# A change to a kernel

A Trainium2 kernel in raw Bass. Each change is traced through the code before it is run; then its result is given, and at the end why.

## The inputs

From the reference program:

~~~python
kernel_name = 'mk_prb_d1_jaxref_r4_a6d52a'
~~~

The reference program's inputs, by name, type and shape:

~~~text
L0_attn_x: float32 [1, 4096, 256]
L0_attn_Wq: float32 [256, 256]
L0_attn_bq: float32 [256]
L0_attn_Wk: float32 [256, 256]
L0_attn_bk: float32 [256]
L0_attn_Wv: float32 [256, 256]
L0_attn_bv: float32 [256]
L0_attn_Wo: float32 [256, 256]
L0_attn_bo: float32 [256]
L0_attn_gamma: float32 [256]
L0_attn_beta: float32 [256]
L0_attn_W1: float32 [256, 1024]
L0_attn_b1: float32 [1024]
L0_attn_W2: float32 [1024, 256]
L0_attn_b2: float32 [256]
L0_ffn_gate_w: float32 [8, 256]
L0_ffn_gate_b: float32 [8]
L0_ffn_up_w: float32 [8, 816, 256]
L0_ffn_up_b: float32 [8, 816]
L0_ffn_gp_w: float32 [8, 816, 256]
L0_ffn_gp_b: float32 [8, 816]
L0_ffn_down_w: float32 [8, 256, 816]
L0_ffn_down_b: float32 [8, 256]
~~~

## The kernel

This version passes the check below. Parts that the changes do not touch are left out, as marked.

~~~python
import concourse.bass as bass
from concourse import mybir
from collections import namedtuple
from contextlib import ExitStack
import numpy as np
F32, F32R = mybir.dt.float32, mybir.dt.float32r
I32, U32 = mybir.dt.int32, mybir.dt.uint32
ALU, ACT, AX = mybir.AluOpType, mybir.ActivationFunctionType, mybir.AxisListType
ds = bass.ds
P = 128
S, D, H, DH, WIN = 4096, 256, 8, 32, 64
KC = D // P
F1 = 4 * D
FC1 = F1 // P
E, F = 8, 816
NT = S // P
GT = 4
FILLS = 6
GN = GT * P
NG = S // GN
WT = GT + 1
WN = WT * P
# ... lines 23 to 25 left out
BT = 2 * P
NF = 2 * S // BT
NS = (2 * S + E * (P - 1)) // P - 2 * NF
NB = NF + NS
SLOTS = NF * BT + NS * P
NE = 26
SMALLS = [*range(NE + 1, NB, 2), NB - 1]
WHOLES = [b for b in range(NB) if b not in SMALLS]
ROW_OF = {b: n * BT for n, b in enumerate(WHOLES)} | {b: NF * BT + n * P for n, b in enumerate(SMALLS)}
assert len(SMALLS) == NS and WHOLES[0:NE + 1] == [*range(NE + 1)]
REC = D + 2
FCH = 7
FR = F - (FCH - 1) * P
GRW = WIN + FR
# ... lines 40 to 46 stand in the diff
BIW = 2 * FCH
EPS = 1e-5
SCALE = float(DH) ** -0.5
FAR = 1e30
C_ID, C_TRI, C_ONE, C_REV, C_TOK, C_BLK = 0, P, 2 * P, 3 * P, 3 * P + E, 3 * P + E + NT
C_EPS = C_BLK + NB
# ... lines 53 to 56 left out
def constants():
# ... lines 58 to 66 left out
    c[:, C_REV:C_REV + E] = E - np.arange(E)
    c[:, C_TOK:C_TOK + NT] = np.arange(P)[:, None] + P * np.arange(NT)[None, :]
    for part in (WHOLES, SMALLS):
# ... lines 70 to 73 left out
V = [f"V{j}" for j in range(WT)]
# ... lines 75 to 80 left out
SEGMENTS = dict(lead=LEAD, first=FIRST, mid=TURN, last=LAST, tail=TAIL)
assert all(len(uses) % 2 == 0 for uses in SEGMENTS.values())
Turn = namedtuple("Turn", "seg g f")
LEADING, OPENING, CLOSING, TRAILING = Turn("lead", 0, 0), Turn("first", 0, 0), Turn("last", NG - 1, NG - 2), Turn("tail", NG, NG - 1)
def uses_before(turn, count):
# ... lines 86 to 88 left out
    if turn.seg == "first":
        return lead
    if turn.seg == "tail":
# ... lines 92 to 101 left out
def turned_rows(turn, n):
    return 1 - n, t_count(1 - n, turn.g * GT + GT, 1 if turn.seg == "last" else 2, turn)
# ... lines 104 to 109 left out
def program(nc, x, wq, wk, wv, wo, w1, w2, gate, rows, cols, gu_rec, dw_rec, bi_rec, const, out):
    xt_dram = nc.dram_tensor("xt_dram", (KC, P, PADROWS), F32, kind="Internal").ap().rearrange("k p s -> p k s")
    xs_dram = nc.dram_tensor("xs_dram", (SLOTS, REC), F32, kind="Internal").ap()
    with ExitStack() as ctx:
        def sems(names):
            return [ctx.enter_context(nc.semaphore(n)) for n in names.split()]
        def phase():
            stack = ExitStack()
            def tile(name, shape, dtype=F32):
                return stack.enter_context(nc.sbuf_tensor(name, [P, *shape] if isinstance(shape, list) else shape, dtype))
# ... lines 120 to 122 left out
        whole, tile = phase()
        ctx.enter_context(whole)
# ... lines 125 to 127 left out
        blk_e = tile("blk_e", (1, 2 * NB), I32)
        dense, tile = phase()
        wq_s, wk_s, wv_s = (tile(n, [2, KC, D], F32R) for n in ("wq_s", "wk_s", "wv_s"))
        xwin = tile("xwin", [KC, WN])
        xw_h, xw_l = (tile(n, [KC, WN], F32R) for n in ("xw_h", "xw_l"))
        k = tile("k", [KC, WN])
# ... lines 134 to 140 left out
        gb_b = tile("gb_b", [E])
# ... lines 142 to 149 left out
        v = tile("v", [WT, H, DH])
# ... lines 151 to 153 left out
        first, tile = phase()
# ... lines 155 to 162 left out
        rt = [tile(f"rt{n}", [NT, E]) for n in range(12)]
        r1 = [tile(f"r1_{n}", [NT]) for n in range(10)]
        r8 = [tile(f"r8_{n}", [E]) for n in range(18)]
        r8i = [tile(f"r8i_{n}", [E], I32) for n in range(3)]
        rb, fold = tile("rb", [NB, E]), tile("fold", [NT, E])
        rbs, new = tile("rbs", [NB]), tile("new", [NB])
        xg_b = tile("xg_b", [GH, GT, D])
        first.close()
# ... lines 171 to 178 left out
        x2t_h, x2t_l = (tile(n, [KC, GN], F32R) for n in ("x2t_h", "x2t_l"))
        h1 = tile("h1", [2, GN])
        h_h, h_l = (tile(n, [FC1, GN], F32R) for n in ("h_h", "h_l"))
# ... lines 182 to 193 stand in the diff
        xt_h, xt_l = (tile(n, [2, KC, BT], F32R) for n in ("xt_h", "xt_l"))
        ht = tile("ht", [2, 2, FCH, BT], F32R)
        ys = tile("ys", [2, 2, D])
# ... lines 197 to 221 left out
        gu_loaded, dw_loaded, bi_loaded, xr_loaded = (sems(f"{n}_0 {n}_1") for n in ("gu_loaded", "dw_loaded", "bi_loaded", "xr_loaded"))
        gu_hi, gu_hi_act, gu_split, dw_hi, dw_split, dw_split_pool = sems("gu_hi gu_hi_act gu_split dw_hi dw_split dw_split_pool")
        silu_warm, last_split = sems("silu_warm last_split")
        ct_full, ct_hi, ct_split = sems("ct_full ct_hi ct_split")
        gu_full, gs_ready, z_ready, hf_ready, hhi_ready, h_split, pad_high = sems("gu_full gs_ready z_ready hf_ready hhi_ready h_split pad_high")
# ... lines 227 to 231 left out
        DENSE = [(wq, wq_s, KC, D), (wk, wk_s, KC, D), (wv, wv_s, KC, D), (w1, w1_s, KC, F1), (w2, w2_s, FC1, D)]
# ... lines 233 to 260 left out
        def before(b, c):
            n = FCH * b + (c - 2 if 3 <= c < FCH - 1 else c - 3 if c < 3 else 0)
            return None if isinstance(b, int) and n <= 0 else n
        def settle(eng):
            eng.sem_inc(passed[eng.engine])
        def through(b, p, n):
            return (b - p) * (n // 2) + n
        def blocks_of(eng, body):
# ... lines 269 to 271 left out
                body(i * 2 + 2, 0)
                body(i * 2 + 3, 1)
            for b in range(NE - 2, NB):
# ... lines 275 to 288 stand in the diff
            turn(OPENING)
            with eng.Fori(0, NG - 2) as f:
                turn(Turn("mid", f + 1, f))
# ... lines 292 to 294 left out
        def _(sp):
# ... lines 296 to 302 left out
            def load_small():
                sp.wait_ge(gate_zero, 1)
                sp.dma_start(gate_s[:, :, 0:E], gate).then_inc(small_loaded, 16)
                sp.dma_start(gb_b[:, :], rows[4:5, 0:E].to_broadcast([P, E])).then_inc(small_loaded, 16)
# ... lines 307 to 313 left out
            def fill(n):
                tiles = SLOTS // P
                first, last = n * tiles // FILLS, (n + 1) * tiles // FILLS
                sp.dma_start(xs_dram.rearrange("(n p) c -> p n c", p=P)[:, first:last, :],
                             across(zrec[:, :], [P, last - first, REC])).then_inc(xs_filled, 16)
            def load_group(g):
                sp.dma_start(xwin[:, :, :], xt_dram[:, :, ds(g * GN, WN)]).then_inc(win_loaded, 16)
            def store_out(g):
                sp.dma_start(out_g[ds(g, 1)].rearrange("o p t d -> p (o t) d"), xn[:, ds(g * GT, GT), :]).then_inc(out_stored, 16)
            def load_residual(g):
                sp.dma_start(xres[:, :, :], x_g[ds(g, 1)].rearrange("o p t d -> p (o t) d")).then_inc(xres_loaded, 16)
# ... lines 325 to 345 left out
            def load_record(dst, records, b, loaded):
                e = sp.value_load(blk_e[0:1, ds(b, 1)], min_val=0, max_val=E - 1)
                new = sp.value_load(blk_e[0:1, ds(b + NB, 1)], min_val=0, max_val=1)
                sp.dma_start(dst, records[ds(e, 1)].rearrange("o p w -> p (o w)"), cond=new).then_inc(loaded, 16)
            def load_gu(b, p, wait=True):
# ... lines 351 to 361 stand in the diff
                    settle(sp)
                    sp.wait_ge(y_kept, (b - 1) * 2)
                    settle(sp)
                if tiles_of(b) == 2:
                    sp.dma_start(xr[:, p], xs_dram[ds(ROW_OF[b] if isinstance(b, int) else b * BT, BT), :].rearrange("(t p) c -> p t c", p=P)).then_inc(xr_loaded[p], 16)
                else:
                    sp.dma_start(xr[:, p, 0], xs_dram[ds(ROW_OF[b], P), :]).then_inc(xr_loaded[p], 16)
            def load_dw(b, p, wait=True):
                if wait:
                    sp.wait_ge(dw_split, (b - 1) * DV)
                    settle(sp)
                    sp.wait_ge(dw_split_pool, (b - 1) * (FCH - DV))
# ... lines 374 to 382 stand in the diff
                settle(sp)
                load_record(bias[:, p], bi_rec, b, bi_loaded[p])
            def turn(at):
# ... lines 386 to 401 left out
            for b in range(2):
                load_gu(b, b, False)
# ... lines 404 to 411 left out
            b, n = m_use(f"F{FC1 - 1}", CLOSING)
            sp.wait_ge(m_full[b], n + 1)
            load_dw(0, 0, False)
# ... lines 415 to 423 stand in the diff
                load_gu(b, p)
                load_dw(b - 1, 1 - p)
                load_rows_of(b, p)
# ... lines 427 to 430 left out
            for b in range(NE - 1, NB):
                load_block(b, b % 2)
            load_dw(NB - 1, (NB - 1) % 2)
            for p in range(2):
                sp.wait_ge(y_sent[p], sent_by(NB, p))
            sp.wait_ge(out_stored, 16 * NG)
        @block.gpsimd
        def _(pool):
            def load_dense(n):
                src, _, chunks, width = DENSE[n]
# ... lines 441 to 444 left out
                pool.dma_start(raw_dense(n).rearrange("p (c n) -> p c n", c=chunks),
# ... lines 446 to 450 left out
            def split_window(g, cs):
                pool.wait_ge(win_loaded, g * 16)
                settle(pool)
                nc.gpsimd.tensor_copy(xw_h[:, :, cs], xwin[:, :, cs]).then_inc(xw_hi, 1)
                pool.wait_ge(xw_hi, g + 1)
                nc.gpsimd.tensor_tensor(xw_l[:, :, cs], xwin[:, :, cs], xw_h[:, :, cs].bitcast(F32), ALU.subtract).then_inc(xw_split, 1)
            def split_first_window():
# ... lines 458 to 460 left out
                for g, to, of in ((0, slice(WIN, WIN + GN), slice(0, GN)), (1, slice(WIN + GN, WN), slice(0, WIN))):
                    wait_copied(pool, g + 1)
                    for k in range(KC):
                        nc.gpsimd.tensor_copy(xw_h[:, k, to], xt[:, g, k, of]).then_inc(first_hi, 1)
                    pool.wait_ge(first_hi, g * KC + KC)
                    for k in range(KC):
                        ins = nc.gpsimd.tensor_tensor(xw_l[:, k, to], xt[:, g, k, of], xw_h[:, k, to].bitcast(F32), ALU.subtract)
# ... lines 468 to 470 left out
            def split_dense(n):
                _, dst, chunks, width = DENSE[n]
# ... lines 473 to 475 left out
                pieces = [slice(at, at + GN) for at in range(0, chunks * width, GN)]
                for cs in pieces:
                    ins = nc.gpsimd.tensor_copy(hi[:, cs], w[:, cs])
                ins.then_inc(wraw_hi, 1)
                pool.wait_ge(wraw_hi, n + 1)
                for cs in pieces:
                    ins = nc.gpsimd.tensor_tensor(lo[:, cs], w[:, cs], hi[:, cs].bitcast(F32), ALU.subtract)
# ... lines 483 to 498 left out
            def add_bias(g):
                for j in range(GT):
                    nc.gpsimd.tensor_tensor(xb[:, j, :], one(xn[:, ds(g * GT + j, 1), :]), bo_b, ALU.add).then_inc(xb_ready, 1)
            b, n = m_use("V4", LEADING)
            pool.wait_ge(m_full[b], n + 1)
            split_window(1, slice(WIN, WN))
# ... lines 505 to 509 left out
            big = [P, NT, E]
# ... lines 511 to 517 left out
            follow(nc.gpsimd.tensor_tensor(rt[11][:, :, :], src[:, :, :], rt[5][:, :, :], ALU.subtract))
# ... lines 519 to 528 left out
            assert done[0] == ROUTE_SLOTS
            split_dense(4)
            def scatter(g):
                for j in range(GT):
                    t = g * GT + j
                    for k in range(2):
                        nc.gpsimd.tensor_copy(stage[:, k, 0:D], one(xn[:, ds(t, 1), :])).then_inc(staged, 1)
                        nc.gpsimd.tensor_copy(stage[:, k, D:REC], one(meta[:, k, ds(t, 1), :])).then_inc(staged, 1)
                        nc.gpsimd.tensor_copy(sidx[:, k:k + 1], slot[:, k, ds(t, 1)]).then_inc(staged, 1)
# ... lines 538 to 552 left out
            with pool.Fori(0, NG - 2) as g:
# ... lines 554 to 558 left out
                split_window(g + 2, slice(WIN, WN))
# ... lines 560 to 569 left out
            def keep_meta(b, p):
                pool.wait_ge(xr_loaded[p], through(b, p, 16))
# ... lines 572 to 575 left out
            def use_meta(b, p):
                pool.wait_ge(y_kept, b * 2 + 2)
                settle(pool)
                if not isinstance(b, int) or b >= 2:
                    pool.wait_ge(y_sent[p], sent_by(b, p) if isinstance(b, int) else (b - p) * 16)
                    settle(pool)
                n = tiles_of(b)
                nc.gpsimd.tensor_copy(dest[:, 2 * p:2 * p + n], kept[:, 2 * p:2 * p + n]).then_inc(meta_ready, 1)
                nc.gpsimd.tensor_copy(wgt[:, p, 0:n], kept_w[:, p, 0:n]).then_inc(meta_ready, 1)
            def dw_low(b, p, c):
# ... lines 586 to 592 stand in the diff
                    pool.wait_ge(h_split, b * FCH + c)
                    settle(pool)
                pool.wait_ge(hhi_ready, b * FCH + (c + 1))
                n = tiles_of(b) * P
                low = ht[0:m, p, 1, c, 0:n] if c < FCH - 1 else ht[WIN:WIN + m, p, 0, c, 0:n]
                nc.gpsimd.tensor_tensor(low, hf[0:m, ring(c), 0:n], ht[0:m, p, 0, c, 0:n].bitcast(F32), ALU.subtract).then_inc(h_split, 1)
                if c == FCH - 1:
                    pool.wait_ge(h_split, b * FCH + FCH)
            def send(b, p):
                pool.wait_ge(y_ready, b + 1)
                if not isinstance(b, int) or b >= 1:
                    settle(pool)
                    pool.wait_ge(y_sent[1 - p], sent_by(b, 1 - p) if isinstance(b, int) else (b + p) * 16)
                settle(pool)
                for t in range(tiles_of(b)):
                    index = dest[:, 2 * p + t:2 * p + t + 1]
                    nc.gpsimd.indirect_dma_start(out, bass.IndirectOffsetOnAxis(index, 0), ys[:, p, t, :], None,
                                                 bounds_check=S - 1, oob_is_err=False, compute_op=ALU.add).then_inc(y_sent[p], 16)
# ... lines 611 to 618 stand in the diff
                            use_meta(b - 1, 1 - p)
                if isinstance(b, int) and b == 2:
                    pool.wait_ge(out_stored, 16 * NG)
                if not isinstance(b, int) or b >= 2:
# ... lines 623 to 628 left out
            for b in range(NE - 1, NB - 1):
                body(b, b % 2)
            last, side = NB - 1, (NB - 1) % 2
            for c in range(DV, FCH):
                dw_low(last - 1, 1 - side, c)
            keep_meta(last, side)
            use_meta(last - 1, 1 - side)
            send(last - 2, side)
            use_meta(last, side)
            send(last - 1, 1 - side)
            send(last, side)
        @block.scalar
        def _(act):
# ... lines 642 to 649 left out
            def copy_group(g):
# ... lines 651 to 655 left out
                nc.scalar.activation(xt[:, g % GH, 0, :], bank[2 * (g % 2)][:, :], ACT.Copy).then_inc(xt_copied[0], 1)
            def copy_logits(h):
                act.wait_ge(gate_full, h + 1)
                nc.scalar.activation(lt[:, h, :], bank[4 + h][:, :], ACT.Copy).then_inc(lt_copied, 1)
# ... lines 660 to 667 left out
            def v_copy(at, j):
                b, n = m_use(f"V{j}", at)
                bk = full(f"V{j}", at)
                nc.scalar.activation(v[:, j, :, :], bk[:, 0:D].rearrange("p (h d) -> p h d", d=DH), ACT.Copy).then_inc(m_free[b], 1)
            def v_late(at, j):
                b, n = late_value(at, j)
                act.wait_ge(t_full[b], n)
                nc.scalar.activation(v[:, j, :, :], t_bank[b][:, 0:D].rearrange("p (h d) -> p h d", d=DH), ACT.Copy).then_inc(t_free[b], 1)
            def v_front(at):
                b, n = m_use("V1", at)
                act.wait_ge(m_full[b], n + 1)
                nc.scalar.activation(v[:, 0, :, :], v[:, GT, :, :], ACT.Copy).then_inc(v_kept, 1)
# ... lines 680 to 686 left out
            def pt_copy(at, j, r):
                act.wait_ge(t_full[r % 2], t_count(r % 2, at.g * GT + j, r // 2 + 1, at))
                nc.scalar.activation(pt[:, r].rearrange("p a n -> p (a n)"), t_bank[r % 2][:, :], ACT.Copy).then_inc(t_free[r % 2], 1)
            def shares_copy(at, j):
                act.wait_ge(t_full[0], t_count(0, at.g * GT + j, 3, at))
                nc.scalar.activation(shares[:, j % 2, :], t_bank[0][:, 0:D], ACT.Copy).then_inc(t_free[0], 1)
            def x2_hi(at):
                for n in range(2):
                    b, uses = turned_rows(at, n)
                    act.wait_ge(t_full[b], uses)
                    nc.scalar.activation(x2t_h[:, :, n * BT:(n + 1) * BT], t_bank[b][:, :].rearrange("p (k c) -> p k c", k=KC), ACT.Copy).then_inc(m_hi, 1)
            def gelu(at):
                for c in range(FC1):
# ... lines 700 to 705 left out
                    nc.scalar.activation(h_h[:, c, :], h1[:, c % 2, :], ACT.Copy).then_inc(gelu_hi, 1)
# ... lines 707 to 711 left out
            for g in range(NG):
# ... lines 713 to 719 left out
                if g == GH + 1:
# ... lines 721 to 723 left out
                    nc.scalar.activation(nbq[:, :], col[:, 0:KC], ACT.Copy, scale=-SCALE).then_inc(nbq_ready, 1)
# ... lines 725 to 735 left out
            for j in range(2, WT):
                v_copy(LEADING, j)
            def turn(at):
                g, more = at.g, at.seg != "last"
                for j in range(GT):
# ... lines 741 to 746 left out
                    elif more:
                        v_copy(at, 2)
                    pt_copy(at, j, 2)
                    if more and j == 2:
# ... lines 751 to 754 left out
                    if more and j == 2:
# ... lines 756 to 762 left out
                    if more and j == 2:
                        v_front(at)
                        v_copy(at, 1)
                    elif more and j == GT - 1:
# ... lines 767 to 769 left out
                    if at.seg == "first" and j == 1:
# ... lines 771 to 773 left out
                if more:
# ... lines 775 to 781 left out
            def rows_hi(b, p):
                act.wait_ge(ct_full, b + 1)
                n = tiles_of(b) * P
                nc.scalar.activation(xt_h[:, p, :, 0:n], bank[4][:, :].rearrange("p (k c) -> p k c", k=KC)[:, :, 0:n], ACT.Copy).then_inc(ct_hi, 1)
# ... lines 786 to 792 left out
            def silu(b, p, c):
# ... lines 794 to 797 left out
                if c == 0 and (not isinstance(b, int) or b >= 2):
                    act.wait_ge(y_full, b - 1)
                act.wait_ge(hf_ready, b * FCH + (c + 1))
# ... lines 801 to 816 stand in the diff
                for c in range(FCH + 1):
                    if c < FCH:
                        gate_bias(b, p, c)
                    if c >= 1:
                        silu(b, p, c - 1)
                    if c == ROWS_AT and more:
# ... lines 823 to 829 stand in the diff
            for c in range(FCH - GA, FCH):
                gu_high(0, 0, c)
            rows_hi(0, 0)
# ... lines 833 to 835 left out
            dw_high(0, 0)
            wait_dense_done(act)
            for c in range(FCH - GA, FCH):
                gu_high(1, 1, c)
# ... lines 840 to 842 left out
        def _(dve):
# ... lines 844 to 870 left out
            big = [P, NT, E]
            rev = across(cst[:, C_REV:C_REV + E], big)
            logits, one1, one2 = rt[0], rt[2], rt[6]
            def add_gate_bias(h):
                dve.wait_ge(logits_full, h + 1)
                link(nc.vector.tensor_tensor(logits[:, h * NT // 2:(h + 1) * NT // 2, :].rearrange("p (n t) e -> p n t e", t=GT),
                                             bank[4 + h][:, :].rearrange("p (t n c) -> p n t c", t=GT, n=GH)[:, :, :, 0:E],
                                             gb_b[:, :].rearrange("p (a b e) -> p a b e", a=1, b=1).to_broadcast([P, GH, GT, E]), ALU.add))
# ... lines 879 to 886 left out
            def route_second():
                link(nc.vector.scalar_tensor_tensor(rt[3][:, :, :], one1[:, :, :], -3e38, logits[:, :, :], ALU.mult, ALU.add))
                pick(rt[3], r1[2], one2, rt[4], r1[3])
                link(nc.vector.tensor_tensor(rt[7][:, :, :], logits[:, :, :], spread(r1[0][:, :], big), ALU.subtract))
                link(nc.vector.tensor_tensor(r1[5][:, :], r1[2][:, :], r1[0][:, :], ALU.subtract))
                assert steps[0] == ROUTE_EXP
                link(nc.vector.tensor_tensor(rt[9][:, :, :], one1[:, :, :], one2[:, :, :], ALU.add))
                assert steps[0] == ROUTE_PICKS
# ... lines 895 to 905 left out
            def keep_counts(at):
                for n, part in enumerate((rt[3], rt[5])):
                    bk, free = full(f"C{n}", at)
                    nc.vector.tensor_copy(part[:, :, :], bk[:, 0:NT * E].rearrange("p (t e) -> p t e", e=E)).then_inc(free, 1)
# ... lines 910 to 913 left out
            def route_starts():
# ... lines 915 to 918 left out
                halves, pairs = r8[6], r8[0]
                link(nc.vector.tensor_scalar(halves[:, :], r8i[1][:, :], 1.0, None, ALU.mult))
                link(nc.vector.tensor_scalar(pairs[:, :], r8i[2][:, :], 1.0, None, ALU.mult))
                link(nc.vector.tensor_tensor(pairs[:, E - 1:E], halves[:, E - 1:E], pairs[:, E - 1:E], ALU.subtract))
                def summed(src, dsts):
                    for n, dst in enumerate(dsts):
                        ahead = 1 << n
                        link(nc.vector.tensor_tensor(dst[:, ahead:E], src[:, ahead:E], src[:, 0:E - ahead], ALU.add))
# ... lines 927 to 932 left out
                link(nc.vector.tensor_tensor(full[:, 1:E], ends[:, 1:E], ends[:, 0:E - 1], ALU.subtract))
                link(nc.vector.tensor_copy(full[:, 0:1], ends[:, 0:1]))
                single = r8[7]
                link(nc.vector.scalar_tensor_tensor(single[:, :], full[:, :], -2.0, halves[:, :], ALU.mult, ALU.add))
                link(nc.vector.tensor_scalar(single[:, :], single[:, :], 0.0, None, ALU.max))
                singles = summed(single, r8[8:11])
                link(nc.vector.tensor_tensor(r8[11][:, :], singles[:, :], single[:, :], ALU.subtract))
                link(nc.vector.tensor_tensor(r8[12][:, :], ends[:, :], full[:, :], ALU.subtract))
# ... lines 941 to 947 left out
            def route_blocks():
                pairs = slice(NE + 1, NB)
                for at, ends in ((slice(0, NB), r8[3]), (pairs, r8[10]), (slice(NB - 1, NB), r8[10])):
                    count = (at.stop - at.start) // (2 if at is pairs else 1)
                    wide = [P, count, E]
# ... lines 953 to 959 left out
                link(nc.vector.tensor_scalar(rbs[0:1, :], rbs[0:1, :], float(E - 1), None, ALU.min))
                link(nc.vector.tensor_copy(new[0:1, :], cst[0:1, C_ONE:C_ONE + NB]))
                link(nc.vector.tensor_tensor(new[0:1, 2:NB], rbs[0:1, 2:NB], rbs[0:1, 0:NB - 2], ALU.not_equal))
                link(nc.vector.tensor_copy(blk_e[0:1, NB:2 * NB], new[0:1, :]))
                nc.vector.tensor_copy(blk_e[0:1, 0:NB], rbs[0:1, :]).then_inc(slots_ready, 1)
# ... lines 965 to 968 left out
            def k_lead(n):
                c, half = n // 2, n % 2
                bk, free = full(f"K{n}", LEADING)
                nc.vector.tensor_scalar(k[:, c, half * WN // 2:(half + 1) * WN // 2], bk[:, 0:WN // 2], col[:, 2 + c:3 + c], None, ALU.add).then_inc(free, 1)
            def k_front(at):
                full("K0", at)
                nc.vector.tensor_copy(k[:, :, 0:P], k[:, :, GN:WN]).then_inc(k_kept, 1)
                dve.wait_ge(k_kept, at.g + 1)
            def k_copy(at, c):
                bk, free = full(f"K{c}", at)
                nc.vector.tensor_scalar(k[:, c, P:WN], bk[:, :], col[:, 2 + c:3 + c], None, ALU.add).then_inc(free, 1)
# ... lines 980 to 1012 left out
            def attention_stats(at, j):
# ... lines 1014 to 1021 left out
                nc.vector.scalar_tensor_tensor(x2[:, j, :], x2[:, j, :], mv2[:, j, 0:1], gam_b, ALU.subtract, ALU.mult).then_inc(scaled, 1)
# ... lines 1023 to 1029 left out
            def x2_lo(at, n):
# ... lines 1031 to 1033 left out
                cs = slice(n * BT, (n + 1) * BT)
                nc.vector.tensor_tensor(x2t_l[:, :, cs], t_bank[b][:, :].rearrange("p (k c) -> p k c", k=KC), x2t_h[:, :, cs].bitcast(F32), ALU.subtract).then_inc(t_free[b], 1)
            def gelu_lo(g, c):
                dve.wait_ge(gelu_hi, g * FC1 + (c + 1))
                nc.vector.tensor_tensor(h_l[:, c, :], h1[:, c % 2, :], h_h[:, c, :].bitcast(F32), ALU.subtract).then_inc(gelu_split, 1)
            def dense_sum(at, j):
# ... lines 1040 to 1044 left out
                nc.vector.tensor_tensor(one(xn[:, ds(at.f * GT + j, 1), :]), bk[:, 0:D], xres[:, j, :], ALU.add).then_inc(free, 1)
# ... lines 1046 to 1071 left out
            def turn(at):
                g, more = at.g, at.seg != "last"
                for j in range(GT):
                    ahead = more or j < GT - 1
                    mask = end if at.seg == "last" and j == GT - 2 else mid
# ... lines 1077 to 1079 left out
                    if j == 0 and at.seg != "first":
# ... lines 1081 to 1091 left out
                    if more and j == 2:
# ... lines 1093 to 1096 left out
                    if j == 0 and at.seg == "first":
                        wait_first_done(dve)
                        route_second()
                    elif j == 1 and at.seg == "first":
# ... lines 1101 to 1104 left out
                    elif j == 1 and at.seg != "first":
# ... lines 1106 to 1109 left out
                    if more and j == 2:
                        k_copy(at, 1)
                    if at.seg == "first":
# ... lines 1113 to 1118 left out
                if at.seg != "first":
# ... lines 1120 to 1125 left out
                if at.seg != "first":
# ... lines 1127 to 1131 left out
            turns_of(dve, turn)
            gelu_lo(NG - 1, FC1 - 1)
            def gu_high(b, p, c, chunk=FCH - 1):
                if c == 0 or chunk < FCH - 1:
# ... lines 1136 to 1153 stand in the diff
                if c == FCH - 1:
                    dve.wait_ge(last_split, c)
                n = tiles_of(b) * P
                low = ht[0:m, p, 1, c, 0:n] if c < FCH - 1 else ht[WIN:WIN + m, p, 0, c, 0:n]
                nc.vector.tensor_tensor(low, hf[0:m, ring(c), 0:n], ht[0:m, p, 0, c, 0:n].bitcast(F32), ALU.subtract).then_inc(last_split, 1)
# ... lines 1159 to 1165 stand in the diff
                if isinstance(b, int) and b == NB - 1 and n > FCH * b:
                    dve.wait_ge(last_split, n - FCH * b)
                elif n is not None:
                    dve.wait_ge(h_split, n)
# ... lines 1170 to 1176 left out
            def rows_lo(b, p):
                dve.wait_ge(ct_hi, b + 1)
                n = tiles_of(b) * P
                nc.vector.tensor_tensor(xt_l[:, p, :, 0:n], bank[4][:, :].rearrange("p (k c) -> p k c", k=KC)[:, :, 0:n], xt_h[:, p, :, 0:n].bitcast(F32),
                                        ALU.subtract).then_inc(ct_split, 1)
            def weigh(b, p):
                dve.wait_ge(y_full, b + 1)
                dve.wait_ge(meta_ready, b * 2 + 2)
                if not isinstance(b, int) or b >= 2:
                    dve.wait_ge(y_sent[p], sent_by(b, p) if isinstance(b, int) else (b - p) * 16)
                for t in range(tiles_of(b)):
                    ins = nc.vector.tensor_scalar(ys[:, p, t, :], bank[5 + p][:, t * D:(t + 1) * D], wgt[:, p, t:t + 1], None, ALU.mult)
                ins.then_inc(y_ready, 1)
            def body(b, p):
                dve.wait_ge(bi_loaded[p], through(b, p, 16))
# ... lines 1192 to 1210 stand in the diff
                    up_times_gate(0, 0, c)
                    gu_low(1, 1, c)
                    if c == ROWS_AT:
                        rows_lo(1, 1)
                    if c >= FCH - DV:
                        gu_high(2, 0, c - (FCH - DV), c - (FCH - DV))
            def body_second():
                dve.wait_ge(bi_loaded[1], 16)
                for c in range(FCH):
                    up_times_gate(1, 1, c)
                    if c == 2:
                        dw_low(0, 0)
                    if c < FCH - GA:
                        gu_low(2, 0, c)
                    if c == ROWS_AT:
                        rows_lo(2, 0)
                for c in range(FCH - GA):
                    gu_high(3, 1, c)
                for c in range(FCH - GA, FCH):
                    gu_low(2, 0, c)
            def body_last(b, p):
                dve.wait_ge(bi_loaded[p], through(b, p, 16))
                weigh(b - 2, p)
                for c in range(FCH):
# ... lines 1235 to 1237 left out
                    if c == 1:
                        dw_low(b - 1, 1 - p)
                    if c == 3:
                        dw_low(b, p)
                        dw_low_rest(b, p)
                h_low(b, p, FCH - 1)
            def gu_first(*chunks):
                for c in chunks:
                    if c < FCH - GA:
                        gu_high(0, 0, c)
                    gu_low(0, 0, c)
# ... lines 1249 to 1260 left out
            for c in range(FCH - GA):
                gu_high(1, 1, c)
# ... lines 1263 to 1269 left out
            for b in range(NE - 2, NB - 1):
                body(b, b % 2)
            body_last(NB - 1, (NB - 1) % 2)
            for b in (NB - 2, NB - 1):
                weigh(b, b % 2)
        @block.tensor
        def _(pe):
# ... lines 1277 to 1300 left out
            def take(name, at, after=()):
# ... lines 1302 to 1306 left out
                if not isinstance(n, int) or n > 0:
                    pe.wait_ge(m_free[b], n)
                return m_bank[b], m_full[b]
            every = slice(None)
            def parts(w, k, cs):
                return [w[:, part, k, cs] for part in range(2)]
            def pair(h, l, *index):
                return [h[index], l[index]]
            def query(at, c):
                bk, full = take(f"Q{c}", at)
                for k in range(KC):
                    ins = passes(bk[:, :], parts(wq_s, k, slice(c * P, (c + 1) * P)), pair(xw_h, xw_l, every, k, slice(WIN, WIN + GN)), k == 0, k == KC - 1)
                ins.then_inc(full, 1)
            def keys_lead(n):
                c, half = n // 2, n % 2
                bk, full = take(f"K{n}", LEADING)
                for k in range(KC):
                    ins = passes(bk[:, 0:WN // 2], parts(wk_s, k, slice(c * P, (c + 1) * P)),
                                 pair(xw_h, xw_l, every, k, slice(half * WN // 2, (half + 1) * WN // 2)), k == 0, k == KC - 1)
                ins.then_inc(full, 1)
            def keys(at, c):
                bk, full = take(f"K{c}", at)
                for k in range(KC):
                    ins = passes(bk[:, :], parts(wk_s, k, slice(c * P, (c + 1) * P)), pair(xw_h, xw_l, every, k, slice(P, WN)), k == 0, k == KC - 1)
                ins.then_inc(full, 1)
            def values(at, j):
                bk, full = take(f"V{j}", at)
                for k in range(KC):
                    ins = passes(bk[:, 0:D], pair(xw_h, xw_l, every, k, slice(j * P, (j + 1) * P)), parts(wv_s, k, every), k == 0, k == KC - 1)
                ins.then_inc(full, 1)
            def values_late(at, j):
                b, n = late_value(at, j)
                pe.wait_ge(t_free[b], n)
                for k in range(KC):
                    ins = passes(t_bank[b][:, 0:D], pair(xw_h, xw_l, every, k, slice(j * P, (j + 1) * P)), parts(wv_s, k, every), k == 0, k == KC - 1)
                ins.then_inc(t_full[b], 1)
            def scores(at, j):
# ... lines 1344 to 1346 left out
                for c in range(KC):
                    for r in range(PAIRS):
                        rows = slice(r * DH, (r + 1) * DH)
# ... lines 1350 to 1391 left out
            def widen(at):
                bk, full = take("F0", at)
                for n in range(2):
                    b, uses = turned_rows(at, n)
                    pe.wait_ge(t_free[b], uses + 1)
                    cs = slice(n * BT, (n + 1) * BT)
                    for k in range(KC):
                        ins = passes(bk[:, cs], parts(w1_s, k, slice(0, P)), pair(x2t_h, x2t_l, every, k, cs), k == 0, k == KC - 1)
                ins.then_inc(full, 1)
                for c in range(1, FC1):
                    bk, full = take(f"F{c}", at)
                    for k in range(KC):
                        ins = passes(bk[:, :], parts(w1_s, k, slice(c * P, (c + 1) * P)), pair(x2t_h, x2t_l, every, k, every), k == 0, k == KC - 1)
                    ins.then_inc(full, 1)
            def narrow(at, j, chunks):
# ... lines 1407 to 1417 left out
            def counts(at):
                pe.wait_ge(route, ROUTE_PICKS)
                for n, ones in enumerate((C_TRI, C_ONE)):
                    bk, full = take(f"C{n}", at)
                    nc.tensor.matmul(bk[:, 0:NT * E], cst[:, ones:ones + P], rt[9][:, :, :].rearrange("p t e -> p (t e)"), start=True, stop=True).then_inc(full, 1)
# ... lines 1423 to 1462 left out
            def turn(at):
                g, more = at.g, at.seg != "last"
# ... lines 1465 to 1528 left out
            def turn_rows(b, p):
                pe.wait_ge(xr_loaded[p], through(b, p, 16))
# ... lines 1531 to 1535 left out
            def gate_up(b, p):
                pe.wait_ge(ct_split, b + 1)
                rows = tiles_of(b) * P
                for c in range(FCH):
                    pe.wait_ge(gu_split, b * FCH + (c + 1))
# ... lines 1541 to 1552 left out
            def down(b, p):
                if isinstance(b, int) and b == 0:
                    wait_dense_done(pe)
                last = isinstance(b, int) and b == NB - 1
                pe.wait_ge(dw_split, b * DV + DV)
                if last:
                    pe.wait_ge(dw_split, b * DV + FCH)
# ... lines 1560 to 1564 left out
                for t in range(tiles_of(b)):
                    for c in range(FCH - 1):
                        if t == 0 and c >= DV and not last:
                            pe.wait_ge(dw_split_pool, b * (FCH - DV) + (c - DV + 1))
                        passes(bank[5 + p][:, t * D:(t + 1) * D], [ht[:, p, i, c, t * P:(t + 1) * P] for i in range(2)],
                               [dw_s[p][:, i, c * D:(c + 1) * D] for i in range(2)], c == 0, False)
                    if t == 0 and not last:
                        pe.wait_ge(dw_split_pool, b * (FCH - DV) + (FCH - DV))
# ... lines 1573 to 1617 left out
    for n, (name, last) in enumerate((("gp_b", 0), ("up_b", WIN))):
# ... lines 1619 to 1633 left out
~~~

## The check

Each version is built for the chip and then run in the instruction-level simulator with its race detector on. The run must end, and the outputs must be finite and agree with the reference within bounds. A version can fail by a data race, a semaphore race, a deadlock, NaN or inf, wrong values, a read of memory that it has not written, or a refusal by the build. The simulator fills memory that was never written with NaN and refuses most reads of bytes that still belong to an earlier tile. The race detector takes semaphore waits and drains, with what follows from them, as order. Queue order serves between TensorE's matmuls and transposes, except in the row-tile case below; on another engine it does not order a compute instruction's write after an earlier compute instruction's read, whatever the distance. It also counts as data races, when nothing orders them, two engines on one PSUM bank and 32-partition quadrant, reads included; two matmuls from different row tiles of one tiling mode into one bank and quadrant; and two Pool instructions in which different Q7 cores both read or both write the same 16 partitions, the cores being counted from each operand's start partition. A wait on an engine's compute instruction covers its earlier compute instructions. Most reads of SBUF or PSUM bytes last written under another tensor's name are refused, padding included.

## Change 1, to the kernel above

~~~diff
--- before.py
+++ after.py
@@ -40,7 +40,6 @@
 GUC = 2 * KC * P
 GUW = (FCH - 1) * GUC + KC * GRW
 DWW = FCH * D
-GAP = 2
 ROWS_AT = 4
 DV = 4
 GA = 3
@@ -182,12 +181,11 @@
         second.close()
         dense.close()
         third, tile = phase()
-        raw_gu = tile("raw_gu", [2, FCH - 1, GUC + GAP])
-        raw_gl = tile("raw_gl", [2, KC * GRW])
+        raw_gu = tile("raw_gu", [2, GUW])
         xr = tile("xr", [2, 2, REC])
-        raw_dw = tile("raw_dw", [2, FCH, D + GAP])
+        raw_dw = tile("raw_dw", [2, DWW])
         bias = tile("bias", [2, BIW])
-        assert 2 * (GUW + (FCH - 1) * GAP) <= 3 * 2 * KC * D + 3 * KC * WN
+        assert 2 * GUW <= 3 * 2 * KC * D + WT * D + 2 * KC * WN
         gs, hf = (tile(n, [4, BT]) for n in ("gs", "hf"))
         gu_s = [tile(n, [2, GUW], F32R) for n in ("gu_s1", "gu_s0")][::-1]
         dw_s = [tile(n, [2, DWW], F32R) for n in ("dw_s1", "dw_s0")][::-1]
@@ -275,14 +273,16 @@
                 body(b, b % 2)
         def tiles_of(b):
             return 1 if isinstance(b, int) and b in SMALLS else 2
+        def late(b):
+            return isinstance(b, int) and b - 1 in SMALLS
+        def early(b):
+            return isinstance(b, int) and b in SMALLS and not late(b)
+        def high_count(b, c):
+            return (FCH - GA) * b + (GA * sum(early(n) for n in range(b)) if isinstance(b, int) else 0) + (c + 1)
+        def high_count_act(b, c):
+            return GA * b - (GA * sum(early(n) for n in range(b)) if isinstance(b, int) else 0) + (c + 1 - (FCH - GA))
         def sent_by(b, p):
             return 16 * sum(tiles_of(n) for n in range(p, b, 2))
-        def gu_raw(p, c):
-            return raw_gu[:, p, c, 0:GUC] if c < FCH - 1 else raw_gl[:, p]
-        def dw_raw(p, first, last):
-            return raw_dw[:, p, first:last, 0:D]
-        def chunks(ap):
-            return ap.rearrange("p (c d) -> p c d", d=D)
         def gu_cols(c):
             return slice(c * GUC, (c + 1) * GUC if c < FCH - 1 else GUW)
         def turns_of(eng, turn):
@@ -351,11 +351,7 @@
                 if wait:
                     sp.wait_ge(gu_split, (b - 1) * FCH)
                 settle(sp)
-                e = sp.value_load(blk_e[0:1, ds(b, 1)], min_val=0, max_val=E - 1)
-                new = sp.value_load(blk_e[0:1, ds(b + NB, 1)], min_val=0, max_val=1)
-                whole = (FCH - 1) * GUC
-                sp.dma_start(raw_gu[:, p, :, 0:GUC], gu_rec[ds(e, 1), :, 0:whole].rearrange("o p (c w) -> p (o c) w", w=GUC), cond=new).then_inc(gu_loaded[p], 16)
-                sp.dma_start(raw_gl[:, p], gu_rec[ds(e, 1), :, whole:GUW].rearrange("o p w -> p (o w)"), cond=new).then_inc(gu_loaded[p], 16)
+                load_record(raw_gu[:, p], gu_rec, b, gu_loaded[p])
             def load_rows_of(b, p, wait=True):
                 if wait:
                     sp.wait_ge(ct_full, b - 1)
@@ -374,9 +370,9 @@
                 settle(sp)
                 e = sp.value_load(blk_e[0:1, ds(b, 1)], min_val=0, max_val=E - 1)
                 new = sp.value_load(blk_e[0:1, ds(b + NB, 1)], min_val=0, max_val=1)
-                whole, tail = slice(0, FCH - 1), slice(FCH - 1, FCH)
+                whole, tail = slice(0, DWW - D), slice(DWW - D, DWW)
                 for at, of, cs in ((slice(0, P), slice(0, P), whole), (slice(0, WIN), slice(0, WIN), tail), (slice(WIN, P), slice(0, WIN), tail)):
-                    sp.dma_start(raw_dw[at, p, cs, 0:D], dw_rec[ds(e, 1), of, cs.start * D:cs.stop * D].rearrange("o p (c d) -> p (o c) d", d=D), cond=new).then_inc(dw_loaded[p], 16)
+                    sp.dma_start(raw_dw[at, p, cs], dw_rec[ds(e, 1), of, cs].rearrange("o p w -> p (o w)"), cond=new).then_inc(dw_loaded[p], 16)
             def load_bias(b, p, wait=True):
                 if wait:
                     sp.wait_ge(z_ready, (b - 1) * FCH)
@@ -415,9 +411,9 @@
             load_bias(0, 0, False)
             load_bias(1, 1, False)
             load_dw(1, 1, False)
+            load_gu(2, 0)
             wait_dense_done(sp)
             store_out(NG - 1)
-            load_gu(2, 0)
             load_rows_of(2, 0)
             load_bias(2, 0)
             def load_block(b, p):
@@ -586,7 +582,7 @@
                 cs = slice(c * D, (c + 1) * D)
                 if c == DV:
                     pool.wait_ge(dw_hi, b * 2 + 2)
-                nc.gpsimd.tensor_tensor(dw_s[p][:, 1, cs], raw_dw[:, p, c, 0:D], dw_s[p][:, 0, cs].bitcast(F32), ALU.subtract).then_inc(dw_split_pool, 1)
+                nc.gpsimd.tensor_tensor(dw_s[p][:, 1, cs], raw_dw[:, p, cs], dw_s[p][:, 0, cs].bitcast(F32), ALU.subtract).then_inc(dw_split_pool, 1)
             def h_low(b, p, c):
                 m = P if c < FCH - 1 else FR
                 if c == FCH - 1:
@@ -611,8 +607,9 @@
             def body(b, p):
                 for c in range(FCH):
                     h_low(b, p, c)
-                    if c < FCH - DV and (not isinstance(b, int) or b >= 1):
-                        dw_low(b - 1, 1 - p, DV + c)
+                    at = 3 if early(b) else 0
+                    if at <= c < at + FCH - DV and (not isinstance(b, int) or b >= 1):
+                        dw_low(b - 1, 1 - p, DV + c - at)
                     if c == 2:
                         keep_meta(b, p)
                         if not isinstance(b, int) or b >= 1:
@@ -801,16 +798,17 @@
                 nc.scalar.activation(ht[0:m, p, 0, c, 0:n], hf[0:m, ring(c), 0:n], ACT.Copy).then_inc(hhi_ready, 1)
             def gu_high(b, p, c):
                 if c == FCH - GA:
-                    act.wait_ge(gu_loaded[p], through(b, p, 32))
+                    act.wait_ge(gu_loaded[p], through(b, p, 16))
                     if not isinstance(b, int) or b >= 2:
                         act.wait_ge(gu_full, (b - 1) * FCH)
-                nc.scalar.activation(gu_s[p][:, 0, gu_cols(c)], gu_raw(p, c), ACT.Copy).then_inc(gu_hi_act, 1)
-            def dw_high(b, p):
+                nc.scalar.activation(gu_s[p][:, 0, gu_cols(c)], raw_gu[:, p, gu_cols(c)], ACT.Copy).then_inc(gu_hi_act, 1)
+            def dw_high(b, p, halves=(0, 1)):
                 act.wait_ge(dw_loaded[p], through(b, p, 48))
                 if not isinstance(b, int) or b >= 2:
                     act.wait_ge(y_full, b - 1)
-                for first, last in ((0, DV), (DV, FCH)):
-                    nc.scalar.activation(chunks(dw_s[p][:, 0, first * D:last * D]), dw_raw(p, first, last), ACT.Copy).then_inc(dw_hi, 1)
+                for half in halves:
+                    cs = slice(DV * D, DWW) if half else slice(0, DV * D)
+                    nc.scalar.activation(dw_s[p][:, 0, cs], raw_dw[:, p, cs], ACT.Copy).then_inc(dw_hi, 1)
             def body(b, p):
                 act.wait_ge(bi_loaded[p], through(b, p, 16))
                 more = not isinstance(b, int) or b < NB - 1
@@ -823,7 +821,9 @@
                         rows_hi(b + 1, 1 - p)
                     if c == 1 and not more:
                         dw_high(b, p)
-                if more and (not isinstance(b, int) or b >= 1):
+                    if c in (1, 2) and early(b):
+                        dw_high(b - 1, 1 - p, (c - 1,))
+                if more and (not isinstance(b, int) or b >= 1) and not early(b + 1):
                     for c in range(FCH - GA, FCH):
                         gu_high(b + 1, 1 - p, c)
                     dw_high(b, p)
@@ -1136,18 +1136,18 @@
                     if not isinstance(b, int) or b >= 2:
                         dve.wait_ge(gu_full, (b - 2) * FCH + (chunk + 1))
                         settle(dve)
-                    dve.wait_ge(gu_loaded[p], through(b, p, 32))
-                nc.vector.tensor_copy(gu_s[p][:, 0, gu_cols(c)], gu_raw(p, c)).then_inc(gu_hi, 1)
+                    dve.wait_ge(gu_loaded[p], through(b, p, 16))
+                nc.vector.tensor_copy(gu_s[p][:, 0, gu_cols(c)], raw_gu[:, p, gu_cols(c)]).then_inc(gu_hi, 1)
             def gu_low(b, p, c):
-                if c < FCH - GA:
-                    dve.wait_ge(gu_hi, b * (FCH - GA) + (c + 1))
+                if c < FCH - GA or early(b):
+                    dve.wait_ge(gu_hi, high_count(b, c))
                 else:
-                    dve.wait_ge(gu_hi_act, b * GA + (c + 1 - (FCH - GA)))
-                nc.vector.tensor_tensor(gu_s[p][:, 1, gu_cols(c)], gu_raw(p, c), gu_s[p][:, 0, gu_cols(c)].bitcast(F32), ALU.subtract).then_inc(gu_split, 1)
+                    dve.wait_ge(gu_hi_act, high_count_act(b, c))
+                nc.vector.tensor_tensor(gu_s[p][:, 1, gu_cols(c)], raw_gu[:, p, gu_cols(c)], gu_s[p][:, 0, gu_cols(c)].bitcast(F32), ALU.subtract).then_inc(gu_split, 1)
             def dw_low_rest(b, p):
                 dve.wait_ge(dw_hi, b * 2 + 2)
                 cs = slice(DV * D, DWW)
-                nc.vector.tensor_tensor(chunks(dw_s[p][:, 1, cs]), dw_raw(p, DV, FCH), chunks(dw_s[p][:, 0, cs].bitcast(F32)), ALU.subtract).then_inc(dw_split, FCH - DV)
+                nc.vector.tensor_tensor(dw_s[p][:, 1, cs], raw_dw[:, p, cs], dw_s[p][:, 0, cs].bitcast(F32), ALU.subtract).then_inc(dw_split, FCH - DV)
             def h_low(b, p, c):
                 m = P if c < FCH - 1 else FR
                 dve.wait_ge(hhi_ready, b * FCH + (c + 1))
@@ -1159,7 +1159,7 @@
             def dw_low(b, p):
                 dve.wait_ge(dw_hi, b * 2 + 1)
                 cs = slice(0, DV * D)
-                nc.vector.tensor_tensor(chunks(dw_s[p][:, 1, cs]), dw_raw(p, 0, DV), chunks(dw_s[p][:, 0, cs].bitcast(F32)), ALU.subtract).then_inc(dw_split, DV)
+                nc.vector.tensor_tensor(dw_s[p][:, 1, cs], raw_dw[:, p, cs], dw_s[p][:, 0, cs].bitcast(F32), ALU.subtract).then_inc(dw_split, DV)
             def up_times_gate(b, p, c):
                 dve.wait_ge(gs_ready, b * FCH + (c + 1))
                 n = before(b, c)
@@ -1192,19 +1192,22 @@
                 more = not isinstance(b, int) or b < NB - 1
                 for c in range(FCH):
                     up_times_gate(b, p, c)
-                    if more and c < FCH - GA:
+                    if late(b + 1) and c < FCH - GA:
+                        gu_high(b + 1, 1 - p, c)
+                    if c < FCH - GA or early(b + 1):
                         gu_low(b + 1, 1 - p, c)
-                    if c == 1:
+                    if c == (3 if early(b) else 1):
                         dw_low(b - 1, 1 - p)
                     if c == 2 and (not isinstance(b, int) or b >= 2):
                         weigh(b - 2, p)
                     if more and c == ROWS_AT:
                         rows_lo(b + 1, 1 - p)
-                if not isinstance(b, int) or b < NB - 2:
-                    for c in range(FCH - GA):
+                if not isinstance(b, int) or b < NB - 2 and not late(b + 2):
+                    for c in range(FCH if early(b + 2) else FCH - GA):
                         gu_high(b + 2, p, c)
-                for c in range(FCH - GA, FCH):
-                    gu_low(b + 1, 1 - p, c)
+                if not early(b + 1):
+                    for c in range(FCH - GA, FCH):
+                        gu_low(b + 1, 1 - p, c)
             def body_first():
                 dve.wait_ge(bi_loaded[0], 16)
                 for c in range(FCH):
~~~

### Trace

1. Hunks in order.
- `GAP` is removed.
- `raw_gu` becomes `[2, GUW]`, `raw_gl` goes, `raw_dw` becomes `[2, DWW]`; the overlap assert gets a new right side.
- New helpers `late`, `early`, `high_count`, `high_count_act`; `gu_raw`, `dw_raw`, `chunks` go.
- SP `load_gu`: one DMA instead of two, `gu_loaded[p]` +16 a block.
- SP `load_dw`: flat column slices, still three DMAs.
- SP: `load_gu(2, 0)` moves before `wait_dense_done(sp)`.
- Pool `dw_low`: flat read; pool `body`: `dw_low` shifted by 3 when `early(b)`.
- ACT `gu_high` waits on 16; `dw_high` takes `halves`; ACT `body` adds `dw_high(b - 1)` at c = 1, 2 when `early(b)`, and skips its tail when `early(b + 1)`.
- DVE `gu_high`, `gu_low`, `dw_low`, `dw_low_rest`: flat reads, new counts on `gu_hi`, `gu_hi_act`; DVE `body` reordered.

2. Constants. NF = 32, NS = (8192 + 1016)//128 − 64 = 71 − 64 = 7, NB = 39. SMALLS = [27, 29, 31, 33, 35, 37, 38]. `late(b)` holds for 28, 30, 32, 34, 36, 38 (and 39). `early(b)` holds for 27, 29, 31, 33, 35, 37; 38 is late, not early. Inside hardware loops b is not an int, and both helpers return False. The integer `body` loop on DVE is `range(NE - 2, NB - 1)` = 24..37.

3. Do the `gu_hi` counts match? DVE `body(25)` tail: `early(27)`, so seven `gu_high(27)`. Before it the count is 4·27 = 108; `high_count(27, c)` = 108 + c + 1, up to 115. `body(26)` runs `gu_low(27, c)` for all seven c inside the loop. Its tail skips `gu_high(28)` because `late(28)`. The precedence is `not int or (b < NB-2 and not late)`, as intended. `body(27)` issues `gu_high(28, c)` for c < 4, giving 116..119; `high_count(28, c)` = 112 + 3 + c + 1 = 116..119. Tail: seven `gu_high(29)`, 120..126; `high_count(29, 0)` = 116 + 3 + 1 = 120. Last: `body(37)` does `gu_high(38)` in the loop, `high_count(38, 3)` = 152 + 18 + 4 = 174; running total 38·4 + 6·3 + 4 = 174. All agree.

4. `gu_hi_act`. ACT skips `gu_high(27)` at the tail of `body(26)`. At the tail of `body(27)`, `early(28)` is false, so `gu_high(28, 4..6)` raises 81 to 82..84; `high_count_act(28, 4)` = 84 − 3 + 1 = 82. For 38: 114 − 18 + 1 = 97, after 32 ACT blocks at 3 each = 96. `gu_split` still gains 7 a block in c order, since `body(27)` runs c 0..3 in the loop and 4..6 at the tail.

5. `dw_hi` order. `dw_high(26)` moves into `body(27)` at c = 1 (half 0, count 53) and c = 2 (half 1, count 54); `dw_high(27)` follows at that body's tail (55, 56). Waits `b * 2 + 1` and `b * 2 + 2` keep their meaning. The write to `dw_s[p]` stays behind `act.wait_ge(y_full, b - 1)`.

6. Can these waits form a cycle? In ACT `body(27)` at c = 1, `dw_high(26)` needs `y_full >= 25`, that is `down(24)`. The printed `silu(27, c = 0)` just before already waits `y_full >= 26`. It also needs `dw_loaded` for 26, issued in SP's `load_block(27)` after `load_gu(27)`, which needs `gu_split >= 26·7` from DVE `body(25)`. DVE `dw_low(26)` at c = 3 and pool `dw_low(26, 4)` at c = 3 wait on `dw_hi` 53 and 54. ACT's c = 2 needs `z_ready` for chunk 1 of block 27, produced by DVE before c = 3. Pool `send(25)` and `use_meta(26)` timing: `use_meta(26)` at c == 2 waits `y_kept`, a pool-side count from `keep_meta`. PE's placement of `down(26)` against `gate_up(28)` is left out. `gu_high(28)` in DVE `body(27)` at c = 0 waits `gu_full >= 26·7 + 7`, already passed, and `gu_loaded` for 28. SP's `load_gu(28)` waits `gu_split >= 27·7`, met at the end of `body(25)`, but follows `load_dw(26)` and `load_rows_of(27)`. `load_dw(26)` needs `dw_split >= 25·4`, from `dw_low(24)` in `body(25)`. No printed wait points backwards.

7. Overwrite of `gu_s[p]` hi chunks 4..6 by DVE for block 27. The wait at c == 0 is `gu_full >= (b - 2)·7 + 7` with `chunk = 6`, covering every PE read of block 25. DVE's own earlier reads of `gu_s[1]` hi by `gu_low(25, 4..6)` at the tail of `body(24)` are covered: PE `gate_up(25)` waited on `gu_split` for each chunk before incrementing `gu_full`. Closed transitively.

8. `gu_loaded`: one DMA of 16 per block, `through(b, p, 16)` = (b − p)·8 + 16; b = 2, p = 0 gives 32, the second load. `body_first` calls `gu_high(2, 0, ...)` through the same changed line. Next load on the same semaphore waits `gu_split`, after the waiters passed.

9. Layout of `raw_gu` over dense tiles. F32 words per partition: GUW = 6·512 + 2·(64 + 48) = 3296 with WIN = 64, so 2·GUW = 6592. WN = 640, KC·WN = 1280. The old assert: 2·(3296 + 12) = 6616 ≤ 3072 + 3840 = 6912, matching `wq_s, wk_s, wv_s, xwin, xw_h, xw_l` in printed allocation order; but old `raw_gu` plus `raw_gl` is 6168 + 448 = 6616 words. The new assert: 3072 + 1280 + 2560 = 6912 ≥ 6592, so it passes. Its wording names `v`, though the printed order places `v` later; the number is equal and the real footprint shrinks by 24 words, still within the first six tiles. Tiles after shift down: `xr` starts at 6592, `raw_dw` at 6592 + 1032 = 7624 instead of 7648, and spans 3584 words instead of 3612, ending at 11208 against 11260. Whether those early loads (`load_dw(0)`, `load_bias`) are guarded against the tiles beneath rests on the printed wait on `m_full` before `load_dw(0, 0, False)` and on the tiles of lines 134 to 140, which are left out. Start 7624 and 7648 both lie within `k` (6912..8192); the end moves lower. `bias` moves down to 11208, which could cross a tile boundary not printed.

10. The moved `load_gu(2, 0)`. It writes `raw_gu[:, 0]`, words 0..3295, already written by `load_gu(0, 0, False)` before the dense phase ended. It keeps `sp.wait_ge(gu_split, 7)`, which follows all `gu_low(0, c)` reads, and those follow the `gu_hi` and `gu_hi_act` reads. Could `gu_split >= 7` depend on `store_out(NG - 1)`? DVE `gu_first` does the block-0 splits before the body loop; ACT's `gu_high(0, 0, c)` precedes `wait_dense_done(act)`. `out_stored` is waited only by pool at b == 2. No cycle is visible. With `cond=new` false the old record stays under the same name, so reads are of written bytes.

11. Operands. Flat FP32 reads of `raw_gu`, `raw_dw`; all of GUW and DWW are loaded, the tail of `raw_dw` on both partition halves. Both SBUF inputs start at partition 0. Engines and memories are unchanged in kind; space shrinks.

12. Weighing. Counts on `gu_hi`, `gu_hi_act`, `dw_hi`, `gu_loaded` agree at 27, 28, 29 and 38; no certain fault appears. The riskiest new access is DVE's `gu_high(27, 1, 4..6)` into `gu_s[1]`, closed by `dve.wait_ge(gu_full, (b - 2) * FCH + (chunk + 1))`. Remaining risk lies in the shifted phase-three tiles over unprinted dense tiles and in PE's unprinted order. The forecast is a pass.

Verdict before the run: it passes the check (chance of passing: 72 in 100).

### Result

The version failed with a data race.

~~~text
RaceCondition: Serialization hazard (Pool instruction with Q7 core 4 writing SBUF partitions 64-79 then Pool instruction with Q7 core 0 writing SBUF partitions 64-79): the earlier instruction is Pool instruction #871 and engine Pool is only synchronized with Pool instructions through #870 when the current instruction issues; two Q7 cores both reading, or both writing, the same 16 SBUF partitions at the same time can corrupt data and hang the Pool engine (seen on trn2 hardware). Make the Pool engine wait for the earlier instruction's completion before it issues the current one.
Earlier instruction:
I-3366 :  PL TensorTensor out=[dt.float32r@dw_s0_set+3328:[[3584, 128], [1, 256]]] in=[dt.float32@raw_dw_set+1536:[[3584, 128], [1, 256]], dt.float32@dw_s0_set+1536:[[3584, 128], [1, 256]]] op=AluOpType.subtract  update:S[dw_split_pool]++1
Current instruction:
I-3370 :  PL TensorTensor wait:S[hhi_ready]>=196 out=[dt.float32r@ht_set+463872:[[7168, 48], [1, 128]]] in=[dt.float32@hf_set+768:[[1024, 48], [1, 128]], dt.float32@ht_set+5120:[[7168, 48], [1, 128]]] op=AluOpType.subtract  update:S[h_split]++1
~~~

## Trying a fix

Earlier #871 writes dw_s0_set+3328 = 1792 + 6·256 and bumps dw_split_pool: dw_low(26, 0, 6), whose core 4 writes partitions 64-79. The current one waits hhi_ready >= 196 = 27·7 + 7 and writes ht from partition 64 with core 0: h_low(27, 1, 6). Its h_split wait of 27·7 + 6 covers Pool work through h_low(27, 1, 5), #870. With `at = 3 if early(b) else 0`, dw_low runs at c = 3, 4, 5, so chunk 6 falls after #870. Formerly c = 0, 1, 2 put it earlier. The repair must place every dw_low before h_low(5), or wait on dw_split_pool. Starting at 2 suffices, adds no wait, and mends all six early blocks. The closing Pool loop has no h_low after it.

~~~diff
--- before.py
+++ after.py
@@ -608,5 +608,5 @@
                 for c in range(FCH):
                     h_low(b, p, c)
-                    at = 3 if early(b) else 0
+                    at = 2 if early(b) else 0
                     if at <= c < at + FCH - DV and (not isinstance(b, int) or b >= 1):
                         dw_low(b - 1, 1 - p, DV + c - at)
~~~

Chunks 4 to 6 now run at c = 2, 3, 4, before h_low(5), so the existing h_split wait covers them. The new first step needs dw_hi 54 for block 26; ACT issues that half at its c = 2, before the silu(2) on which Pool's h_low(2) already waits, so no cycle appears. Counts and space stay. What remains is a fault after block 27 that the first one hid, likely only in unprinted PE order. Chance of passing: 88 in 100.

The patched version passed the check.

The run confirms that starting at 2 clears the reported hazard and that no hidden fault follows in the simulator; the patched version was not run on a chip. The patch cures the fault by order alone. It gives up one step of the change's delay of Pool's `dw_low`. A wait on `dw_split_pool` before the last `h_low` would keep the shift of 3, but no run tested it. The "must" of the try is too strong: a `dw_low` issued after the last `h_low` and its `pool.wait_ge(h_split, b * FCH + FCH)` would also be ordered.

## Why change 1 failed

The check's rule decides the case: two Pool instructions in which different Q7 cores write the same 16 partitions need a wait that covers the earlier one, or an explicit drain, between them, even on different tensors. The Trainium skill ("GPSIMD Engine Reference") agrees that consecutive Pool instructions do not order the cores. Before the change, `dw_low` ended at c = 2, well inside the cover of `pool.wait_ge(h_split, b * FCH + c)`. The message reports corruption and hangs on trn2; a chip was not run.

The trace in hindsight. Step 1 listed "`dw_low` shifted by 3 when `early(b)`", but only step 6 returned to it, and only for cycles: "pool `dw_low(26, 4)` at c = 3". No step ran the pool loop to c = 5 and 6 or looked at the new neighbour of the last `dw_low`. Step 11 checked "Both SBUF inputs start at partition 0" and left out the output of `h_low` at `WIN`. The printed `ht[WIN:WIN + m, ...]`, the wait on `h_split` before it and the stated Q7 rule were enough to find the fault. Step 12 is therefore wrong that the remaining risk lies in the tiles over unprinted dense tiles and in PE's unprinted order: the fault was in the printed Pool loop.

One correction to step 6: `gu_split >= 26·7` is met at the end of DVE `body(24)`, not `body(25)`. Step 10 is also wrong that `out_stored` is waited "only by pool at b == 2": SP's last printed line is `sp.wait_ge(out_stored, 16 * NG)`, though that wait adds no cycle. The counts of steps 3 to 5 and 9 hold.

To carry over. When a Pool instruction is moved within a loop, write out the Pool order through the last trip. Look for two instructions with no wait that covers the earlier one and no explicit drain between them in which different Q7 cores both read or both write the same 16 partitions, counting the cores from each operand's start partition. A wait on an earlier instruction's count does not cover what is issued after that instruction.
